# A change to a kernel

A Trainium2 kernel in raw Bass. Each change is traced through the code before it is run; then its result is given, and at the end why.

## The inputs

From the reference program:

~~~python
kernel_name = 'mk_vit_tower_cls_d1_tok_img768_r4_720362'
~~~

The reference program's inputs, by name, type and shape:

~~~text
x: float32 [16, 3, 96, 96]
cls_tok: float32 [1, 1, 192]
L0_tok_W_emb: float32 [768, 192]
L0_tok_b_emb: float32 [192]
L0_tok_pos_embedding: float32 [1, 37, 192]
L0_tok_cls_token: float32 [1, 1, 192]
L0_attn_qkv_w: float32 [576, 192]
L0_attn_out_w: float32 [192, 192]
L0_attn_anchor_q: float32 [1, 12, 192]
L0_attn_w_local: float32 []
L0_attn_w_stride: float32 []
L0_attn_w_global: float32 []
L0_ffn_Wg: float32 [192, 8]
L0_ffn_W1: float32 [8, 192, 768]
L0_ffn_b1: float32 [8, 768]
L0_ffn_W2: float32 [8, 768, 192]
L0_ffn_b2: float32 [8, 192]
~~~

## The kernel

This version passes the check below. Parts that the changes do not touch are left out, as marked.

~~~python
from contextlib import ExitStack
import numpy as np
import concourse.bass as bass
from concourse import mybir
F32 = mybir.dt.float32
F32R = mybir.dt.float32r
I32 = mybir.dt.int32
U32 = mybir.dt.uint32
ALU = mybir.AluOpType
ACT = mybir.ActivationFunctionType
AX = mybir.AxisListType
IMAGES = 16
CH, SIDE, PATCH = 3, 96, 16
GRID = SIDE // PATCH
D = 192
SEQ = GRID * GRID + 2
TOK = IMAGES * SEQ
PER = 3
GTOK = PER * SEQ
GROUPS = -(-IMAGES // PER)
HALF = D // 2
HEADS, HD = 12, 16
HH = HEADS // 2
ANCH = 12
HA = HH * ANCH
TW = 2 * HD
PAIRS = HALF // TW
WIN, STRIDE = 12, 3
KS = 4
KCH = CH * PATCH * PATCH // 128
E, DF = 8, 768
FCH = DF // 128
TOP = 2
SLOTS = 128
REGION = -(-TOK // SLOTS)
EXTRA = (TOP * TOK - 1) // SLOTS
TILES = E + EXTRA
EMPTY = E * REGION
ROW = D + 2
PASS = DF // 2
AHEAD = 4
WARM = 30
HEAD = 128
TAIL = D - HEAD
DIRECT = GROUPS - 3
REPEATS = ((0, 1, 2), (3, 4, 5), (6, 7))
# ... lines 47 to 52 stand in the diff
def group(g):
    n = min(PER, IMAGES - PER * g)
    return g * GTOK, n * SEQ, n
CONSTS = {
    "ident": (128, 128),
    "band": (GTOK + 1, GTOK),
    "blk": (HALF, HALF),
    "ablk": (HA, HALF),
    "vmask": (GTOK, 2 * PER),
    "strided": (GTOK, GTOK),
    "tri": (GTOK, E * E),
    "order": (GTOK, E),
    "before": (GTOK, GTOK),
    "region": (1, E),
    "number": (128, GROUPS + 1),
    "repeat": (SEQ, GTOK),
    "expert": (1, E),
    "full": (1, E * (REGION - 1)),
    "tile": (1, EXTRA * E),
}
OFF = {}
_at = 0
for _n, (_p, _c) in CONSTS.items():
    OFF[_n] = _at
    _at += _c
CONST_COLS = _at
def constants():
    c = np.zeros((128, CONST_COLS), np.float32)
    def put(name, a):
        p, n = CONSTS[name]
        c[:p, OFF[name]:OFF[name] + n] = a.reshape(p, n)
    put("ident", np.eye(128))
    j, s = np.arange(GTOK)[:, None], np.arange(GTOK)[None, :]
    same = j // SEQ == s // SEQ
    band = same & (j >= s - WIN // 2) & (j < s + WIN - WIN // 2)
    pos = np.arange(GTOK) % SEQ
# ... lines 89 to 101 left out
    put("region", e * REGION * SLOTS)
# ... lines 103 to 105 left out
    put("expert", e)
    put("full", e[:, None] * REGION * SLOTS + np.arange(1, REGION)[None, :] * SLOTS)
    put("tile", np.broadcast_to(np.arange(EXTRA)[:, None], (EXTRA, E)))
    return c
def build(nc, x, cls_tok, w_emb, b_emb, pos_emb, cls0, qkv_w, out_w, anchor_q, w_loc, w_str, w_glo,
          wg, w1, b1, w2, b2, consts, out):
    sent = nc.dram_tensor("sent", (EMPTY + 1, SLOTS, ROW), F32).ap()
    sums = nc.dram_tensor("sums", (TOK + SLOTS, D), F32).ap()
    halves = nc.dram_tensor("halves", (2, E, DF), F32).ap()
    with ExitStack() as ctx:
# ... lines 116 to 119 left out
        def sem(name):
            return ctx.enter_context(nc.semaphore(name))
        ps = [ctx.enter_context(nc.psum_tensor(f"ps{i}", [128, 512], F32)) for i in range(8)]
# ... lines 123 to 133 left out
        blank = sb("blank", [SLOTS, ROW])
# ... lines 135 to 137 left out
        own = sb("own", [1, E], I32)
# ... lines 139 to 146 left out
        both = sb("both", [GTOK, GROUPS, E])
# ... lines 148 to 157 left out
        pool(w2_ahead)("w2_ahead", [128, AHEAD, FCH, D])
# ... lines 159 to 205 left out
        w2s = sb("w2s", [128, E, FCH, D])
        w1hi = sb("w1hi", [128, E, 2, DF], F32R)
# ... lines 208 to 211 left out
        tiles = sb("tiles", [1, 4, E])
        ge = sb("ge", [1, 2, EXTRA, E])
        tabf = sb("tabf", [1, 2, EXTRA])
        tab = sb("tab", [1, 2, EXTRA], I32)
        xs = sb("xs", [SLOTS, NS, ROW + TAIL])
        xhi = sb("xhi", [128, 2, 2, SLOTS], F32R)
        xlo = sb("xlo", [128, 2, SLOTS], F32R)
        xend = sb("xend", [END, 2, SLOTS], F32R)
        hid = sb("hid", [SLOTS, DF])
        hidT = sb("hidT", [128, FCH, SLOTS])
        ys = sb("ys", [SLOTS, 2, D])
        def const(name):
            p, n = CONSTS[name]
            return cst[:p, OFF[name]:OFF[name] + n]
        ident = const("ident")
        blk = const("blk")
        ablk = const("ablk")
        band = const("band")
        vmask = const("vmask")
        tri = const("tri")
        strided = const("strided")
        before = const("before")
        ident_in = sem("ident_in")
        consts_in = sem("consts_in")
        x_in = [sem(f"x_in{c}") for c in range(CH)]
        wemb_in = sem("wemb_in")
        qkvw_in = sem("qkvw_in")
        outw_in = sem("outw_in")
        pos_in = sem("pos_in")
        anc_in = sem("anc_in")
        wv_in = sem("wv_in")
        wg_in = sem("wg_in")
        w1_in = sem("w1_in")
        b1_in = sem("b1_in")
        bias_out = sem("bias_out")
# ... lines 247 to 252 stand in the diff
        added = sem("added")
        xs_in = [sem(f"xs_in{i}") for i in range(NS)]
        out_done = sem("out_done")
        pe_patch_turned = sem("pe_patch_turned")
        pe_base = sem("pe_base")
        pe_weights_turned = sem("pe_weights_turned")
        pe_embedded = sem("pe_embedded")
        pe_xhat_turned = sem("pe_xhat_turned")
        pe_qk = sem("pe_qk")
        pe_v = sem("pe_v")
        pe_key_sums = sem("pe_key_sums")
        pe_keys_turned = sem("pe_keys_turned")
        pe_queries_turned = sem("pe_queries_turned")
        pe_on_anchors = sem("pe_on_anchors")
        pe_keys_values = sem("pe_keys_values")
        pe_scores = sem("pe_scores")
        pe_from_anchors = sem("pe_from_anchors")
        pe_heads = sem("pe_heads")
        pe_projected = sem("pe_projected")
        pe_x2_turned = sem("pe_x2_turned")
        pe_logits = sem("pe_logits")
        pe_places = sem("pe_places")
        pe_counts = sem("pe_counts")
        pe_combine_turned = sem("pe_combine_turned")
        pe_out_bias = sem("pe_out_bias")
        pe_tile_turned = sem("pe_tile_turned")
        pe_hidden = sem("pe_hidden")
        pe_hidden_turned = sem("pe_hidden_turned")
        pe_answers = sem("pe_answers")
        dv = sem("dv")
        dv_qx_zero = sem("dv_qx_zero")
        dv_eps = sem("dv_eps")
        dv_posb_zero = sem("dv_posb_zero")
        dv_class_zero = sem("dv_class_zero")
        dv_one = sem("dv_one")
# ... lines 288 to 301 left out
        dv_windows = sem("dv_windows")
        dv_h2 = sem("dv_h2")
        dv_x2 = sem("dv_x2")
        dv_top = sem("dv_top")
        dv_logits = sem("dv_logits")
        dv_places = sem("dv_places")
        dv_both = sem("dv_both")
        dv_row = sem("dv_row")
        dv_combine = sem("dv_combine")
        dv_count = sem("dv_count")
        dv_tab = sem("dv_tab")
        dv_first = sem("dv_first")
        dv_w1_low = sem("dv_w1_low")
        dv_x_low = sem("dv_x_low")
        dv_hidden = sem("dv_hidden")
        dv_hidden_turned = sem("dv_hidden_turned")
        ac_patch_rows = sem("ac_patch_rows")
        ac_patches = sem("ac_patches")
        ac_band_exp = sem("ac_band_exp")
        ac_anchor_exp = sem("ac_anchor_exp")
        ac_base = sem("ac_base")
        ac_root = sem("ac_root")
        ac_weights = sem("ac_weights")
        ac_anchor_sum = sem("ac_anchor_sum")
        ac_xhat_turned = sem("ac_xhat_turned")
        ac_exp = sem("ac_exp")
        ac_v = sem("ac_v")
        ac_keys_turned = sem("ac_keys_turned")
        ac_local_queries = sem("ac_local_queries")
        ac_strided_queries = sem("ac_strided_queries")
        ac_global_queries = sem("ac_global_queries")
        ac_from_anchors = sem("ac_from_anchors")
        ac_heads = sem("ac_heads")
        ac_x2_turned = sem("ac_x2_turned")
        ac_weight_exp = sem("ac_weight_exp")
# ... lines 337 to 342 stand in the diff
        gp = sem("gp")
        gp_anchors = sem("gp_anchors")
        gp_ktok_one = sem("gp_ktok_one")
        gp_blank = sem("gp_blank")
        gp_own = sem("gp_own")
        gp_route_zero = sem("gp_route_zero")
        gp_bias_split = sem("gp_bias_split")
        gp_vexp_zero = sem("gp_vexp_zero")
        gp_blocks_zero = sem("gp_blocks_zero")
        gp_masked_values = sem("gp_masked_values")
        gp_head_values = sem("gp_head_values")
        gp_row = sem("gp_row")
        block = ctx.enter_context(nc.Block())
        def patches_of(wh, k):
            return xT[:, k, :].rearrange("p (b s) -> p b s", s=SEQ)[:, :, 2:SEQ].rearrange(
                "p b (i w) -> p w i b", w=GRID)[:, 3 * wh:3 * wh + 3]
        def patch_rows(c, wh):
            return xr[:, 3 * wh:3 * wh + 3, c * PATCH:(c + 1) * PATCH, :]
        def image_rows(c, wh):
            return ximg[:, c, :, 3 * PATCH * wh:3 * PATCH * (wh + 1)].rearrange("p y (w x) -> p w y x", x=PATCH)
        def load_rows(engine, c, i):
            engine.dma_start(ximg[i * IMAGES:(i + 1) * IMAGES, c].rearrange("p y w -> p (y w)"),
                             x.rearrange("b c (i y) w -> c i b (y w)", y=PATCH)[c, i]).then_inc(x_in[c], 16)
        def turned(u):
            return ps[u % 4][:, 0:3 * ROWS].rearrange("p (w i b) -> p w i b", w=3, b=IMAGES)
        def own_columns(g, kind, imgs):
            return qx[:, g % 2, kind].rearrange("p i (b x) -> p i b x", x=GTOK + SEQ)[:, :, 0:imgs, 0:SEQ]
        def xhat_bank(g):
            return ps[7] if g >= 4 else ps[g % 2]
        def by_image(bank, n, imgs):
            return bank.rearrange("p (i t) -> p i t", i=2)[:, :, 0:n].rearrange("p i (b s) -> p i b s", s=SEQ)
        w1lo = w1s[:].bitcast(F32R)
        def patches_over(engine):
            engine.wait_ge(pe_patch_turned, 2 * KCH)
        def turning_over(engine):
            engine.wait_ge(pe_weights_turned, 6)
            engine.wait_ge(pe_base, 1)
        def embedding_over(engine):
            engine.wait_ge(pe_embedded, GROUPS)
        def attention_over(engine):
            engine.wait_ge(pe_heads, GROUPS)
        @block.sync
        def _(sp):
            for c in range(CH):
                if c == CH - 1:
                    sp.dma_start(wemb[:], w_emb.rearrange("(k p) c -> p k c", p=128)).then_inc(wemb_in, 16)
                for i in range(GRID):
                    if i % 3 < 2:
                        load_rows(sp, c, i)
            sp.dma_start(cst[:, 128:], consts[:, 128:]).then_inc(consts_in, 16)
            sp.wait_ge(dv_posb_zero, 1)
            sp.dma_start(posa[0:1, :], cls_tok.rearrange("a b d -> (a b) d")).then_inc(pos_in, 16)
            sp.dma_start(posa[1:SEQ, :], pos_emb[0]).then_inc(pos_in, 16)
            sp.dma_start(posb[1:2, :], cls0.rearrange("a b d -> (a b) d")).then_inc(pos_in, 16)
            sp.dma_start(posb[2:SEQ, :], b_emb.partition_broadcast(SEQ - 2)).then_inc(pos_in, 16)
            sp.dma_start(qkvw[:], qkv_w.rearrange("(r p) c -> p r c", p=HALF)).then_inc(qkvw_in, 16)
            sp.dma_start(outw[:], out_w.rearrange("(r p) c -> p r c", p=HALF)).then_inc(outw_in, 16)
            sp.dma_start(wgs[:], wg.rearrange("(i p) e -> p i e", p=HALF)).then_inc(wg_in, 16)
            sp.dma_start(b2s[:], b2).then_inc(wg_in, 16)
            sp.wait_ge(x_in[CH - 1], 16 * GRID)
            sp.wait_ge(wemb_in, 16)
            sp.dma_start(b1s[:], b1).then_inc(b1_in, 16)
            sp.dma_start(w1s[TAIL:END, :, 1, :], b1.partition_broadcast(END - TAIL)).then_inc(b1_in, 16)
            for e in range(0, E, 2):
                sp.dma_start(w1s[:, e:e + 2, 0], w1[e:e + 2, 0:HEAD].rearrange("e p f -> p e f")).then_inc(w1_in, 16)
                sp.dma_start(w1s[0:TAIL, e:e + 2, 1], w1[e:e + 2, HEAD:D].rearrange("e p f -> p e f")).then_inc(w1_in, 16)
            sp.wait_ge(gp_blank, 1)
            sp.dma_start(sent.rearrange("r p c -> p r c"),
# ... lines 411 to 417 stand in the diff
            sp.wait_ge(b1_in, 32)
            sp.dma_start(halves[0], b1hi[:].bitcast(F32)).then_inc(bias_out, 16)
            sp.dma_start(halves[1], b1lo[:].bitcast(F32)).then_inc(bias_out, 16)
            sp.wait_ge(bias_out, 32)
# ... lines 422 to 429 stand in the diff
                sp.dma_start(w1hi[TAIL:128, e, 1, :].bitcast(F32), w1hi[0:TAIL, e, 1, :].bitcast(F32)).then_inc(dup_in[batch], 16)
            for e in REPEATS[0]:
                repeat_high(e)
            sp.wait_ge(sent_in, 16 * TOP * GROUPS)
            def load_tile(j):
                if j < E:
                    source = sent[j * REGION]
                else:
                    place_of = sp.value_load(tab[0:1, 1, j - E:j - E + 1], min_val=0, max_val=EMPTY)
                    source = sent[bass.ds(place_of, 1)].rearrange("r p c -> (r p) c")
                sp.dma_start(xs[:, j % NS, 0:D], source[:, 0:D]).then_inc(xs_in[j % NS], 16)
                sp.dma_start(xs[:, j % NS, D:], source[:, HEAD:]).then_inc(xs_in[j % NS], 16)
            for j in range(NS):
                load_tile(j)
            for e in REPEATS[1]:
                repeat_high(e)
            for g in range(GROUPS):
# ... lines 447 to 452 stand in the diff
            for j in range(NS, TILES):
                sp.wait_ge(pe_tile_turned, j - NS + 1)
                sp.wait_ge(added, 16 * (j - NS + 1))
                load_tile(j)
            sp.wait_ge(added, 16 * TILES)
            flat = out.rearrange("b s d -> (b s) d")
            sp.dma_start(flat.rearrange("(q r) c -> q (r c)", q=IMAGES),
                         sums[0:TOK].rearrange("(q r) c -> q (r c)", q=IMAGES)).then_inc(out_done, 16)
            sp.wait_ge(out_done, 16)
        @block.tensor
        def _(pe):
            def hold_clock(bank, count):
                for _ in range(count):
                    pe.matmul(bank[:, 0:128], ones[:], ones[:], start=True, stop=True)
            def hold_clock_aside(bank, count):
                for _ in range(count):
                    pe.matmul(bank[96:128, 0:128], ones[:, 0:32], ones[:], start=True, stop=True)
            pe.wait_ge(dv_one, 1)
            hold_clock(ps[4], WARM)
            pe.wait_ge(ident_in, 16)
            def turn_patches(k):
                for wh in range(2):
                    u = 2 * k + wh
                    if wh:
                        pe.wait_ge(ac_patch_rows, k // 2 + 1)
                    else:
                        pe.wait_ge(dv_patch_rows, k // 2 + 1)
                    if u >= 4:
                        pe.wait_ge(ac_patches if wh else dv_patches, k - 1)
                    for w in range(3):
                        last = pe.transpose(ps[u % 4][:, w * ROWS:(w + 1) * ROWS],
                                            xr[:, 3 * wh + w, 8 * k:8 * k + 8, :].rearrange("p y x -> p (y x)"),
                                            ident[0:ROWS, 0:ROWS])
                    last.then_inc(pe_patch_turned, 1)
            def embed_part(g, k):
# ... lines 488 to 500 left out
            for k in range(KCH):
                turn_patches(k)
                if k == 1:
                    hold_clock(ps[4], 10)
                if k >= 2:
                    first_parts(k - 2)
                if k == 3:
                    hold_clock(ps[4], 4)
# ... lines 509 to 511 left out
            for k, part in enumerate((posa, posb)):
# ... lines 513 to 545 left out
            def xhat_turn(g):
# ... lines 547 to 551 left out
                elif g >= 2:
# ... lines 553 to 558 left out
            hold_clock(ps[1], 2)
            xhat_turn(0)
            hold_clock(ps[1], 2)
            def project_qkv(g):
# ... lines 563 to 569 left out
                elif g == 1:
# ... lines 571 to 716 left out
                pe.matmul(ps[4][0:n, 0:E], before[0:n, 0:n], both[0:n, g, :], start=True, stop=False)
                pe.matmul(ps[4][0:n, 0:E], ones[:, 0:n], run[:, g, :], start=False, stop=True).then_inc(pe_places, 1)
            def turn_combine(gs):
                pe.wait_ge(dv_combine, gs[-1] + 1)
                if gs[0] == 0:
                    pe.wait_ge(dv_keys_values, 2 * GROUPS)
                else:
                    pe.wait_ge(ac_combine_turned, 1)
                for g in gs:
                    n = group(g)[1]
                    last = pe.transpose(ps[5][0:E, (g - gs[0]) * GTOK:(g - gs[0]) * GTOK + n], comb[0:n, g, :], ident[0:n, 0:n])
                last.then_inc(pe_combine_turned, 1)
            def output_biases(gs):
                pe.wait_ge(ac_combine_turned, 1 if gs[0] == 0 else 2)
                if gs[0] == 0:
                    pe.wait_ge(dv_windows, 4 * GROUPS)
                    pe.wait_ge(ac_heads, GROUPS)
                else:
                    pe.wait_ge(dv_places, GROUPS)
                for g in gs:
                    t0, n, _ = group(g)
                    pe.matmul(ps[(6, 7, 4)[g // 2]][0:n, (g % 2) * 256:(g % 2) * 256 + D], cT[:, t0:t0 + n], b2s[:],
                              start=True, stop=True).then_inc(pe_out_bias, 1)
            for t in range(GROUPS + 5):
                if t == 3:
                    pe.wait_ge(wg_in, 32)
                if 0 <= t - 3 < GROUPS:
                    through_anchors(t - 3)
                for m in range(4):
                    if t == 3 and m == 2:
                        hold_clock_aside(ps[5], 10)
                    if t == GROUPS + 2:
                        if m == 0:
                            pe.wait_ge(ac_keys_turned, GROUPS)
                        hold_clock(ps[3], 3)
# ... lines 752 to 759 stand in the diff
                    if m == 0 and 0 <= t - 1 < GROUPS:
                        key_sums(t - 1)
                        turn_keys(t - 1)
                    if m == 0 and 1 <= t < 4:
                        xhat_turn(t + 1)
                    if m == 1 and 0 <= t - 2 < GROUPS:
                        turn_queries(t - 2)
                    if m == 1 and t == 3:
                        xhat_turn(5)
                    if m == 0 and t == GROUPS + 3:
                        hold_clock(ps[3], 3)
                    if m < 2 and 0 <= t - 4 < GROUPS:
                        outputs(t - 4, m)
                    if m == 0 and t == GROUPS + 3:
                        hold_clock(ps[3], 1)
# ... lines 775 to 799 stand in the diff
                    embed(t + 3)
                if t < GROUPS:
                    project_qkv(t)
                if t == 0:
                    turn_anchors()
# ... lines 805 to 845 stand in the diff
                    pe.wait_ge(dv_hidden_turned, j)
                for c in range(2):
                    pe.wait_ge(dv_hidden if c else ac_hidden, j + 1)
                    for k in range(3):
                        last = pe.transpose(ps[4 + c][:, k * 128:(k + 1) * 128],
                                            hid[:, (3 * c + k) * 128:(3 * c + k + 1) * 128], ident)
                    last.then_inc(pe_hidden_turned, 1)
            def answers(j, expert):
                if j >= 2:
                    pe.wait_ge(ac_answers, j - 1)
                pe.wait_ge(ac_hidden_turned, j + 1)
                pe.wait_ge(dv_hidden_turned, j + 1)
                for k in range(FCH):
                    last = pe.matmul(ps[6 + j % 2][:, 0:D], hidT[:, k, :],
# ... lines 860 to 871 stand in the diff
                    pe.wait_ge(dv_w1_low, j + 1)
# ... lines 873 to 887 stand in the diff
                    turn_tokens(j + 2)
                if j == 0:
                    pe.wait_ge(dv_first, GROUPS)
                if j < TILES:
                    turn_hidden(j)
        @block.vector
        def _(ve):
            links = [0]
            def link(ins):
                links[0] += 1
                ins.then_inc(dv, 1)
                ve.wait_ge(dv, links[0])
            ve.memset(ones[:], 1.0).then_inc(dv_one, 1)
            ve.memset(posb[0:1, :], 0.0).then_inc(dv_posb_zero, 1)
            ve.memset(xT[:].rearrange("p k (b s) -> p k b s", s=SEQ)[:, :, :, 0:2], 0.0).then_inc(dv_class_zero, 1)
            ve.memset(epsv[:], EPS_LN).then_inc(dv_eps, 1)
            ve.memset(minus[:], -1.0)
            ve.memset(xhT[HALF:HALF + 1, 0, :], 1.0)
            ve.memset(wT[HALF:HALF + 1, 0, 0:2 * D], 1.0).then_inc(dv_plus_one, 1)
            ve.memset(qx[:], 0.0).then_inc(dv_qx_zero, 1)
            ve.wait_ge(dv_class_zero, 1)
            def anchor_features():
                ve.wait_ge(anc_in, 32)
                ve.tensor_scalar(anc[1][:], anc[0][:], 0.0, None, ALU.min).then_inc(dv_anchors, 1)
                ve.wait_ge(ac_anchor_exp, 1)
                ve.scalar_tensor_tensor(anc[3][:], anc[0][:], 0.0, anc[2][:], ALU.max, ALU.add).then_inc(dv_anchors, 1)
            for c in range(CH):
                ve.wait_ge(x_in[c], 16 * GRID)
                ve.tensor_copy(patch_rows(c, 0), image_rows(c, 0)).then_inc(dv_patch_rows, 1)
                for k in (2 * c, 2 * c + 1):
                    ve.wait_ge(pe_patch_turned, 2 * k + 1)
                    ve.tensor_copy(patches_of(0, k), turned(2 * k)).then_inc(dv_patches, 1)
                if c == 1:
                    anchor_features()
            def blend_from_largest():
# ... lines 923 to 1000 left out
            def own_blocks(g, i):
# ... lines 1002 to 1007 left out
                for r in range(PAIRS):
                    c = slice(TW * r, TW * (r + 1))
# ... lines 1010 to 1157 left out
            attention_over(ve)
            link(ve.tensor_scalar(xend[TAIL:BIAS_LO], ones[TAIL:BIAS_LO, 0:2].unsqueeze(2).broadcast_to([BIAS_LO - TAIL, 2, SLOTS]),
                                  0.0, None, ALU.mult))
            for r in (TAIL, BIAS_LO):
                link(ve.tensor_copy(xend[r:r + 1], ones[r:r + 1, 0:2].unsqueeze(2).broadcast_to([1, 2, SLOTS])))
            def weights_low(e):
                ve.wait_ge(ac_w1_high, e + 1)
                ve.tensor_tensor(w1lo[:, e, 0], w1s[:, e, 0], w1hi[:, e, 0].bitcast(F32), ALU.subtract)
                ve.tensor_tensor(w1lo[0:TAIL, e, 1], w1s[0:TAIL, e, 1], w1hi[0:TAIL, e, 1].bitcast(F32),
                                 ALU.subtract).then_inc(dv_w1_low, 1)
            ve.wait_ge(pe_counts, 1)
            ve.tensor_copy(counts[:], ps[0][0:1, 0:E]).then_inc(dv_count, 1)
            ve.wait_ge(dv_count, 1)
            weights_low(0)
            weights_low(1)
            count, start, end, rest = (tiles[:, k, :] for k in range(4))
            link(ve.tensor_tensor(full[:], counts[:].unsqueeze(2).broadcast_to([1, E, REGION - 1]),
                                  const("full").rearrange("p (e r) -> p e r", e=E), ALU.is_gt))
            link(ve.tensor_reduce(count, full[:], AX.X, ALU.add))
            link(ve.tensor_tensor(ge[:, 0, 0:E, :], count.unsqueeze(1).broadcast_to([1, E, E]),
                                  tri[0:1].rearrange("p (a b) -> p a b", a=E), ALU.mult))
            link(ve.tensor_reduce(start, ge[:, 0, 0:E, :], AX.X, ALU.add))
            link(ve.tensor_tensor(end, start, count, ALU.add))
            link(ve.tensor_scalar(rest, count, -1.0, float(REGION), ALU.mult, ALU.add))
            number = const("tile").rearrange("p (j e) -> p j e", e=E)
            link(ve.tensor_tensor(ge[:, 0], number, end.unsqueeze(1).broadcast_to([1, EXTRA, E]), ALU.is_ge))
            link(ve.tensor_tensor(ge[:, 1], ge[:, 0], rest.unsqueeze(1).broadcast_to([1, EXTRA, E]), ALU.mult))
            link(ve.tensor_reduce(tabf[:], ge[:], AX.X, ALU.add))
            link(ve.tensor_tensor(tabf[:, 1, :], tabf[:, 1, :], number[:, :, 0], ALU.add))
            link(ve.tensor_scalar(tabf[:, 0, :], tabf[:, 0, :], float(E - 1), None, ALU.min))
            link(ve.tensor_scalar(tabf[:, 1, :], tabf[:, 1, :], 1.0, float(EMPTY), ALU.add, ALU.min))
            ve.tensor_copy(tab[:], tabf[:]).then_inc(dv_tab, 1)
            def tokens_low(j):
                ve.wait_ge(ac_x_high, j + 1)
                if j >= 2:
                    ve.wait_ge(pe_hidden, 2 * (j - 1))
# ... lines 1194 to 1206 stand in the diff
                    ve.wait_ge(pe_hidden_turned, 2 * j)
                ve.tensor_scalar(hid[:, PASS:DF], ps[3][:, 0:PASS], 0.0, None, ALU.max).then_inc(dv_hidden, 1)
                if j + 2 < TILES:
                    tokens_low(j + 2)
                ve.wait_ge(pe_hidden_turned, 2 * j + 2)
                if j >= 1:
                    ve.wait_ge(pe_answers, j)
                ve.tensor_copy(hidT[:, 3:6, :].rearrange("p k t -> p (k t)"), ps[5][:, 0:PASS]).then_inc(dv_hidden_turned, 1)
                if j + 2 < E:
                    weights_low(j + 2)
        @block.scalar
        def _(ac):
            ac.dma_start(cst[:, 0:128], consts[:, 0:128]).then_inc(ident_in, 16)
            for c in range(CH):
                for i in range(GRID):
                    if i % 3 == 2:
                        load_rows(ac, c, i)
            ac.wait_ge(dv_one, 1)
            ac.activation(lead[:], ones[0:1, 0:1], ACT.Exp)
            ac.wait_ge(dv_class_zero, 1)
            for c in range(CH):
                ac.wait_ge(x_in[c], 16 * GRID)
                ac.activation(patch_rows(c, 1), image_rows(c, 1), ACT.Copy).then_inc(ac_patch_rows, 1)
                for k in (2 * c, 2 * c + 1):
                    ac.wait_ge(pe_patch_turned, 2 * k + 2)
                    ac.activation(patches_of(1, k), turned(2 * k + 1), ACT.Copy).then_inc(ac_patches, 1)
                if c == 1:
                    ac.wait_ge(dv_anchors, 1)
                    ac.activation(anc[2][:], anc[1][:], ACT.Exp).then_inc(ac_anchor_exp, 1)
                    ac.activation(lead[:], ones[0:1, 0:1], ACT.Sqrt)
            ac.wait_ge(pe_base, 1)
            ac.activation(hbase[:], ps[5][0:GTOK, 0:D], ACT.Copy).then_inc(ac_base, 1)
            ac.wait_ge(dv_eps, 1)
            def root(g, layer):
                t0, n, _ = group(g)
                ac.wait_ge(dv_moments, GROUPS * layer + g + 1)
                ac.activation(rstd[0:n, g:g + 1], mv[0:n, g, 1:2], ACT.Sqrt, bias=epsv[0:n, :]).then_inc(ac_root, 1)
            def xhat_out(g):
                t0, n, _ = group(g)
                ac.wait_ge(pe_xhat_turned, g + 1)
                ac.activation(xhT[0:HALF, :, t0:t0 + n],
                              xhat_bank(g)[0:HALF, 0:2 * GTOK].rearrange("p (i t) -> p i t", i=2)[:, :, 0:n],
                              ACT.Copy).then_inc(ac_xhat_turned, 1)
            def weights_out(m):
                i, r3 = m // 2, m % 2
                ac.wait_ge(pe_weights_turned, m + 1)
                ac.activation(wT[0:HALF, i, 288 * r3:288 * (r3 + 1)], ps[2 + m][0:HALF, 0:288], ACT.Copy).then_inc(ac_weights, 1)
# ... lines 1254 to 1262 left out
            def anchors_out():
                ac.wait_ge(pe_weights_turned, 5)
                ac.activation(woT[:].rearrange("p i c -> p (i c)"), ps[4][0:HALF, 0:2 * D], ACT.Copy).then_inc(ac_weights, 1)
                ac.wait_ge(pe_weights_turned, 6)
                ac.activation(aqs[:], ps[5][0:GTOK, 160:160 + D], ACT.Copy).then_inc(ac_anchor_sum, 1)
                ac.activation(aq[:].rearrange("p i c -> p (i c)"), ps[5][0:HALF, 0:2 * HA], ACT.Copy).then_inc(ac_weights, 1)
            def heads_out(g):
# ... lines 1270 to 1273 left out
                ac.activation(oT[:, g % 2, :, 0:n],
                              ps[7][0:HALF, 0:2 * GTOK].rearrange("p (i t) -> p i t", i=2)[:, :, 0:n], ACT.Copy).then_inc(ac_heads, 1)
            def spread(g):
# ... lines 1277 to 1281 left out
                for hh in range(HH):
                    ins = ac.activation(qlb[:, g % 2, :, hh, 0:n], turned_q, ACT.Copy, scale=blk[:, hh * HD:hh * HD + 1])
# ... lines 1284 to 1286 left out
                ac.activation(own_columns(g, 0, imgs), by_image(ps[2][0:HALF, 2 * GTOK:4 * GTOK], n, imgs), ACT.Copy).then_inc(ac_strided_queries, 1)
# ... lines 1288 to 1290 left out
                ac.activation(qgT[:, g % 2, :, 0:n],
                              ps[1][0:HALF, 0:2 * GTOK].rearrange("p (i t) -> p i t", i=2)[:, :, 0:n], ACT.Copy).then_inc(ac_global_queries, 1)
# ... lines 1293 to 1297 left out
            def x2_out(g):
# ... lines 1299 to 1302 left out
                ac.activation(x2T[:, g % 2, :, 0:n],
                              ps[1][0:HALF, 0:2 * GTOK].rearrange("p (i t) -> p i t", i=2)[:, :, 0:n],
                              ACT.Copy).then_inc(ac_x2_turned, 1)
            ac.wait_ge(dv_qx_zero, 1)
            patches_over(ac)
            def combine_out(c):
                lo, hi = 4 * c * GTOK, (4 * GTOK, TOK)[c]
                ac.wait_ge(pe_combine_turned, c + 1)
                ac.activation(cT[:, lo:hi], ps[5][0:E, 0:hi - lo], ACT.Copy).then_inc(ac_combine_turned, 1)
            def weights_high(e):
                ac.activation(w1hi[:, e, 0], w1s[:, e, 0], ACT.Copy)
                ac.activation(w1hi[0:TAIL, e, 1], w1s[0:TAIL, e, 1], ACT.Copy).then_inc(ac_w1_high, 1)
            for t in range(GROUPS + 5):
                if 0 <= t - 1 < GROUPS:
# ... lines 1317 to 1320 left out
                    ac.activation(kT[:, (t - 1) % 3, :, 0:n],
                                  ps[3][0:HALF, 0:2 * GTOK].rearrange("p (i t) -> p i t", i=2)[:, :, 0:n], ACT.Copy).then_inc(ac_keys_turned, 1)
# ... lines 1323 to 1333 left out
                if t == GROUPS + 3:
# ... lines 1335 to 1337 left out
                    weight(GROUPS - 2)
                    root(GROUPS - 1, 1)
                    combine_out(0)
                    x2_out(GROUPS - 1)
                    weight(GROUPS - 1)
                if 0 <= t - 5 < GROUPS - 2:
                    x2_out(t - 5)
                if 0 <= t - 3 < GROUPS:
                    g = t - 3
                    t0, n, imgs = group(g)
                    ac.wait_ge(pe_from_anchors, g + 1)
                    if g >= 2:
                        ac.wait_ge(pe_heads, g - 1)
                    ac.activation(own_columns(g, 1, imgs), by_image(ps[0][0:HALF, 0:2 * GTOK], n, imgs), ACT.Copy).then_inc(ac_from_anchors, 1)
                if 0 <= t - 6 < GROUPS - 3:
                    weight(t - 6)
                if t < GROUPS:
                    t0, n, _ = group(t)
                    ac.wait_ge(pe_qk, t + 1)
                    if t >= 1:
                        ac.wait_ge(dv_features, t)
                    ac.activation(qkexp[0:n, :], ps[2][0:n, 0:2 * D], ACT.Exp, bias=minus[0:n, :]).then_inc(ac_exp, 1)
                    ac.wait_ge(pe_v, t + 1)
                    if t >= 3:
                        ac.wait_ge(gp_head_values, 2 * (t - 2))
                    ac.activation(vtok[0:n, t % 3, :], ps[3][0:n, 0:D], ACT.Copy).then_inc(ac_v, 1)
                if t == 0:
                    anchors_out()
                    xhat_out(1)
                    root(2, 0)
                    turning_over(ac)
                if t + 3 < GROUPS:
                    root(t + 3, 0)
                if 0 <= t - 4 < GROUPS - 1:
                    root(t - 4, 1)
# ... lines 1373 to 1385 stand in the diff
                    ac.wait_ge(added, 16 * (j - 1))
# ... lines 1387 to 1393 stand in the diff
                ac.wait_ge(pe_hidden, 2 * j + 1)
                if j >= 1:
                    ac.wait_ge(pe_hidden_turned, 2 * j - 1)
                ac.activation(hid[:, 0:PASS], ps[2][:, 0:PASS], ACT.Relu).then_inc(ac_hidden, 1)
                if j >= 1:
                    weigh(j - 1)
                if j + 2 < TILES:
                    tokens_high(j + 2)
                if j + 6 < E:
                    weights_high(j + 6)
                ac.wait_ge(pe_hidden_turned, 2 * j + 1)
                if j >= 1:
                    ac.wait_ge(pe_answers, j)
                ac.activation(hidT[:, 0:3, :].rearrange("p k t -> p (k t)"), ps[4][:, 0:PASS], ACT.Copy).then_inc(ac_hidden_turned, 1)
            weigh(TILES - 1)
        @block.gpsimd
        def _(po):
            linked = {}
            for k, w in enumerate((w_loc, w_str, w_glo)):
                po.dma_start(wv[:, k:k + 1], w.partition_broadcast(GTOK)).then_inc(wv_in, 16)
            for i in range(2):
                po.dma_start(anc[0][:, i, :], anchor_q.rearrange("o a (b d) -> (o a b) d", d=HD)[i * HA:(i + 1) * HA, :]).then_inc(anc_in, 16)
            def link(ins, signal=gp):
                linked[id(signal)] = linked.get(id(signal), 0) + 1
                ins.then_inc(signal, 1)
                po.wait_ge(signal, linked[id(signal)])
            po.wait_ge(dv_anchors, 2)
            po.wait_ge(consts_in, 16)
            for i in range(2):
                link(po.tensor_tensor(aqT[:, i], anc[3][:, i, :].unsqueeze(1).broadcast_to([HA, HH, HD]),
                                      ablk.rearrange("p (a d) -> p a d", d=HD), ALU.mult), gp_anchors)
            link(po.memset(ktok[96:GTOK + 1], 1.0), gp_ktok_one)
            link(po.memset(blank[:, 0:D + 1], 0.0))
            link(po.tensor_copy(blank[:, D + 1:ROW].bitcast(U32), const("number")[:, GROUPS:GROUPS + 1]), gp_blank)
            link(po.tensor_copy(own[:], const("expert")), gp_own)
# ... lines 1429 to 1484 left out
            for j in range(TILES):
# ... lines 1486 to 1488 left out
                po.indirect_dma_start(sums, bass.IndirectOffsetOnAxis(ap=xs[:, j % NS, D + TAIL + 1:].bitcast(U32), axis=0),
# ... lines 1490 to 1509 left out
~~~

## The check

Each version is built for the chip and then run in the instruction-level simulator with its race detector on. The run must end, and the outputs must be finite and agree with the reference within bounds. A version can fail by a data race, a semaphore race, a deadlock, NaN or inf, wrong values, a read of memory that it has not written, or a refusal by the build. The simulator fills memory that was never written with NaN and refuses most reads of bytes that still belong to an earlier tile. The race detector takes semaphore waits and drains, with what follows from them, as order. Queue order serves between TensorE's matmuls and transposes, except in the row-tile case below; on another engine it does not order a compute instruction's write after an earlier compute instruction's read, whatever the distance. It also counts as data races, when nothing orders them, two engines on one PSUM bank and 32-partition quadrant, reads included; two matmuls from different row tiles of one tiling mode into one bank and quadrant; and two Pool instructions in which different Q7 cores both read or both write the same 16 partitions, the cores being counted from each operand's start partition. A wait on an engine's compute instruction covers its earlier compute instructions. Most reads of SBUF or PSUM bytes last written under another tensor's name are refused, padding included.

## Change 1, to the kernel above

~~~diff
--- before.py
+++ after.py
@@ -47,6 +47,7 @@
 BIAS_LO = 96
 END = BIAS_LO + 1
 NS = 6
+FIXED = 4
 EPS_LN = 1e-5
 EPS_DEN = 1e-6
 ROWS = IMAGES * GRID
@@ -247,6 +248,7 @@
         bias_in = sem("bias_in")
         dup_in = [sem(f"dup_in{i}") for i in range(len(REPEATS))]
         w2_in = sem("w2_in")
+        w2_late = sem("w2_late")
         sent_blank = sem("sent_blank")
         sent_in = sem("sent_in")
         sums_in = sem("sums_in")
@@ -337,6 +339,7 @@
         ac_combine_turned = sem("ac_combine_turned")
         ac_w1_high = sem("ac_w1_high")
         ac_x_high = sem("ac_x_high")
+        ac_x_end = sem("ac_x_end")
         ac_hidden = sem("ac_hidden")
         ac_hidden_turned = sem("ac_hidden_turned")
         ac_answers = sem("ac_answers")
@@ -411,7 +414,7 @@
                          blank[:].unsqueeze(1).broadcast_to([SLOTS, EMPTY + 1, ROW])).then_inc(sent_blank, 16)
             sp.dma_start(sums[TOK:], blank[:, 0:D]).then_inc(sums_in, 16)
             def load_w2(e):
-                sp.dma_start(w2s[:, e], w2[e].rearrange("(k p) c -> p k c", p=128)).then_inc(w2_in, 16)
+                sp.dma_start(w2s[:, e], w2[e].rearrange("(k p) c -> p k c", p=128)).then_inc(w2_in if e < AHEAD else w2_late, 16)
             for e in range(AHEAD):
                 load_w2(e)
             sp.wait_ge(gp_bias_split, 2)
@@ -422,8 +425,6 @@
             sp.dma_start(w1s[TAIL:TAIL + 1, :, 1, :], halves[0:1]).then_inc(bias_in, 16)
             sp.dma_start(w1s[BIAS_LO:END, :, 1, :], halves[1:2]).then_inc(bias_in, 16)
             attention_over(sp)
-            for e in range(AHEAD, E):
-                load_w2(e)
             def repeat_high(e):
                 sp.wait_ge(ac_w1_high, e + 1)
                 batch = [e in b for b in REPEATS].index(True)
@@ -447,6 +448,8 @@
                 t0, n, _ = group(g)
                 sp.wait_ge(dv_first, g + 1)
                 sp.dma_start(sums[t0:t0 + n, :], first[0:n, g, :]).then_inc(sums_in, 16)
+            for e in range(AHEAD, E):
+                load_w2(e)
             for e in REPEATS[2]:
                 repeat_high(e)
             sp.wait_ge(dv_tab, 1)
@@ -752,8 +755,6 @@
                     if 0 <= t - 3 < GROUPS:
                         if m % 2 == 0:
                             keys_values(t - 3, m // 2)
-                        elif t < GROUPS + 2:
-                            hold_clock_aside(ps[5], 3)
                         scores(t - 3, m)
                     if m == 0 and t == 2:
                         hold_clock(ps[5], 4)
@@ -775,25 +776,18 @@
                         x2_turn(GROUPS - 2)
                         hold_clock(ps[3], 3)
                         places(GROUPS - 3)
-                    if m == 2 and t == GROUPS + 4:
-                        hold_clock(ps[3], 8)
                     if m == 2:
                         if 0 <= t - 3 < GROUPS:
                             from_anchors(t - 3)
                         if t - 5 == GROUPS - 1 or 0 <= t - 5 < GROUPS - 2:
                             x2_turn(t - 5)
-                if t >= GROUPS + 3:
-                    hold_clock(ps[3], 1)
                 if 0 <= t - 5 < GROUPS:
                     logits(t - 5)
-                if t == GROUPS + 3:
-                    hold_clock(ps[3], 1)
                 if 0 <= t - 6 < GROUPS - 3:
                     places(t - 6)
                 if 0 <= t - 4 < GROUPS:
                     project_out(t - 4)
                 if t == GROUPS + 3:
-                    hold_clock(ps[3], 2)
                     places(GROUPS - 2)
                     turn_combine(range(4))
                 if 1 <= t < GROUPS - 3:
@@ -805,41 +799,42 @@
                     xhat_turn(1)
                     embed(2)
                     embed(3)
-            hold_clock(ps[3], 6)
             places(GROUPS - 1)
             pe.wait_ge(dv_both, 2 * GROUPS)
             pe.matmul(ps[0][0:1, 0:E], ones[:, 0:1], run[:, GROUPS, :], start=True, stop=True).then_inc(pe_counts, 1)
             output_biases(range(4))
             turn_combine(range(4, GROUPS))
-            hold_clock(ps[3], 3)
             output_biases(range(4, GROUPS))
-            hold_clock(ps[3], 26)
             def turn_tokens(j):
                 pe.wait_ge(xs_in[j % NS], 32 * (j // NS + 1))
                 if j >= 2:
                     pe.wait_ge(dv_x_low, j - 1)
+                    pe.wait_ge(ac_x_end, j - 1)
                 pe.transpose(ps[j % 2][:, 0:SLOTS], xs[:, j % NS, 0:HEAD], ident)
                 pe.transpose(ps[j % 2][:, SLOTS:2 * SLOTS],
                              xs[:, j % NS, HEAD:D + TAIL],
                              ident).then_inc(pe_tile_turned, 1)
             def of_expert(weights, expert):
                 return weights[:, bass.ds(expert, 1)].rearrange("p e f -> p (e f)")
-            def hidden(j, expert):
-                pe.wait_ge(ac_x_high, j + 1)
-                pe.wait_ge(dv_x_low, j + 1)
-                for c in range(2):
-                    if j >= 1:
-                        pe.wait_ge(dv_hidden if c else ac_hidden, j)
-                    cols = slice(c * PASS, (c + 1) * PASS)
-                    products = ((xhi[:, j % 2, 0, :], w1hi[:, :, 0, cols]),
-                                (xlo[:, j % 2, :], w1hi[:, :, 0, cols]),
-                                (xhi[:, j % 2, 0, :], w1lo[:, :, 0, cols]),
-                                (xhi[:, j % 2, 1, :], w1hi[:, :, 1, cols]),
-                                (xend[:, j % 2, :], w1lo[0:END, :, 1, cols]))
-                    for n, (xx, ww) in enumerate(products):
-                        last = pe.matmul(ps[2 + c][:, 0:PASS], xx, of_expert(ww, expert),
-                                         start=(n == 0), stop=(n == len(products) - 1))
-                    last.then_inc(pe_hidden, 1)
+            def hidden(j, expert, c):
+                if c == 0:
+                    pe.wait_ge(ac_x_high, j + 1)
+                if j >= 1:
+                    pe.wait_ge(dv_hidden if c else ac_hidden, j)
+                cols = slice(c * PASS, (c + 1) * PASS)
+                products = ((xhi[:, j % 2, 0, :], w1hi[:, :, 0, cols]),
+                            (xhi[:, j % 2, 0, :], w1lo[:, :, 0, cols]),
+                            (xend[:, j % 2, :], w1lo[0:END, :, 1, cols]),
+                            (xlo[:, j % 2, :], w1hi[:, :, 0, cols]),
+                            (xhi[:, j % 2, 1, :], w1hi[:, :, 1, cols]))
+                for n, (xx, ww) in enumerate(products):
+                    if c == 0 and n == 2:
+                        pe.wait_ge(ac_x_end, j + 1)
+                    if c == 0 and n == 3:
+                        pe.wait_ge(dv_x_low, j + 1)
+                    last = pe.matmul(ps[2 + c][:, 0:PASS], xx, of_expert(ww, expert),
+                                     start=(n == 0), stop=(n == len(products) - 1))
+                last.then_inc(pe_hidden, 1)
             def turn_hidden(j):
                 if j >= 1:
                     pe.wait_ge(ac_hidden_turned, j)
@@ -860,12 +855,13 @@
                                      of_expert(w2s[:, :, k, :], expert),
                                      start=(k == 0), stop=(k == FCH - 1))
                 last.then_inc(pe_answers, 1)
+            pe.wait_ge(gp_own, 1)
+            experts = {}
+            for j in range(FIXED):
+                experts[j] = pe.value_load(own[0:1, j:j + 1], min_val=0, max_val=E - 1)
             pe.wait_ge(dv_count, 1)
             turn_tokens(0)
-            turn_tokens(1)
-            pe.wait_ge(gp_own, 1)
             pe.wait_ge(bias_in, 32)
-            experts = {}
             for j in range(TILES + 1):
                 if j < E:
                     pe.wait_ge(ac_w1_high, j + 1)
@@ -873,15 +869,21 @@
                     for batch, repeated in enumerate(REPEATS):
                         if j == repeated[0]:
                             pe.wait_ge(dup_in[batch], 16 * len(repeated))
-                    experts[j] = pe.value_load(own[0:1, j:j + 1], min_val=0, max_val=E - 1)
+                    if j >= FIXED:
+                        experts[j] = pe.value_load(own[0:1, j:j + 1], min_val=0, max_val=E - 1)
                 elif j < TILES:
                     if j == E:
                         pe.wait_ge(dv_tab, 1)
                     experts[j] = pe.value_load(tab[0:1, 0, j - E:j - E + 1], min_val=0, max_val=E - 1)
                 if j < TILES:
-                    hidden(j, experts[j])
+                    hidden(j, experts[j], 0)
+                    if j == 0:
+                        turn_tokens(1)
+                    hidden(j, experts[j], 1)
                 if j == 1:
-                    pe.wait_ge(w2_in, 16 * E)
+                    pe.wait_ge(w2_in, 16 * AHEAD)
+                if j == AHEAD + 1:
+                    pe.wait_ge(w2_late, 16 * (E - AHEAD))
                 if j >= 1:
                     answers(j - 1, experts[j - 1])
                 if j + 2 < TILES:
@@ -1194,13 +1196,15 @@
                 ve.tensor_tensor(xlo[:, j % 2, :], ps[j % 2][:, 0:SLOTS], xhi[:, j % 2, 0].bitcast(F32), ALU.subtract)
                 ve.tensor_tensor(xhi[TAIL:128, j % 2, 1, :], ps[j % 2][TAIL:128, SLOTS:2 * SLOTS],
                                  xhi[TAIL:128, j % 2, 1].bitcast(F32), ALU.subtract).then_inc(dv_x_low, 1)
-            tokens_low(0)
-            tokens_low(1)
-            for g in range(GROUPS):
+            def first_sum(g):
                 t0, n, _ = group(g)
                 ve.wait_ge(pe_out_bias, 2 * (g // 2) + 2)
                 ve.tensor_tensor(first[0:n, g, :], ps[(6, 7, 4)[g // 2]][0:n, (g % 2) * 256:(g % 2) * 256 + D],
                                  h[0:n, g, :], ALU.add).then_inc(dv_first, 1)
+            for g in range(GROUPS):
+                first_sum(g)
+            tokens_low(0)
+            tokens_low(1)
             for j in range(TILES):
                 ve.wait_ge(pe_hidden, 2 * j + 2)
                 if j >= 1:
@@ -1373,13 +1377,15 @@
                 if t >= GROUPS + 3:
                     weights_high(t - GROUPS - 2)
             weights_high(3)
+            combine_out(1)
             weights_high(4)
             def tokens_high(j):
                 ac.wait_ge(pe_tile_turned, j + 1)
                 if j >= 2:
                     ac.wait_ge(pe_hidden, 2 * (j - 1))
-                ac.activation(xhi[:, j % 2], ps[j % 2][:, 0:2 * SLOTS].rearrange("p (i t) -> p i t", i=2), ACT.Copy)
-                ac.activation(xend[0:TAIL, j % 2, :], ps[j % 2][0:TAIL, SLOTS:2 * SLOTS], ACT.Copy).then_inc(ac_x_high, 1)
+                ac.activation(xhi[:, j % 2], ps[j % 2][:, 0:2 * SLOTS].rearrange("p (i t) -> p i t", i=2),
+                              ACT.Copy).then_inc(ac_x_high, 1)
+                ac.activation(xend[0:TAIL, j % 2, :], ps[j % 2][0:TAIL, SLOTS:2 * SLOTS], ACT.Copy).then_inc(ac_x_end, 1)
             def weigh(j):
                 ac.wait_ge(pe_answers, j + 1)
                 if j >= 2:
@@ -1387,7 +1393,6 @@
                 ac.activation(ys[:, j % 2, :], ps[6 + j % 2][:, 0:D], ACT.Copy,
                               scale=xs[:, j % NS, D + TAIL:D + TAIL + 1]).then_inc(ac_answers, 1)
             weights_high(5)
-            combine_out(1)
             tokens_high(0)
             tokens_high(1)
             for j in range(TILES):
~~~

### Trace

1. The diff, hunk by hunk.
- `FIXED = 4`; new semaphores `w2_late` and `ac_x_end`.
- `load_w2`: experts 4..7 increment `w2_late`; those loads move from after `attention_over(sp)` to after the `sums` stores.
- TensorE warm-ups removed: `hold_clock_aside(ps[5], 3)` and several `hold_clock(ps[3], ..)`.
- `turn_tokens` gains `ac_x_end >= j - 1` (banks ps[0], ps[1]).
- `hidden` is split by `c`, its products are reordered and its waits spread (`xhi`, `xlo`, `xend`, ps[2], ps[3]).
- Four `value_load`s of `own` are hoisted; `turn_tokens(1)` moves between `hidden(0, .., 0)` and `hidden(0, .., 1)`.
- The `w2_in` wait becomes 64; `w2_late >= 64` at j = 5.
- VectorE: the `first` sums (ps[6], ps[7], ps[4]) move ahead of `tokens_low(0)` and `tokens_low(1)`.
- ScalarE: `combine_out(1)` moves ahead of `weights_high(4)`; `ac_x_high` moves to the first activation of `tokens_high`, `ac_x_end` goes on the second.

2. Numbers. SEQ = 38, TOK = 608, GROUPS = 6, EXTRA = 1215 // 128 = 9, TILES = 17, TAIL = 64, END = 97, PASS = 384.

3. w2 semaphores. Four loads give `w2_in` = 64 and four give `w2_late` = 64; both waits take the full count, so no partial sum meets them. `answers(0..3)` read experts 0..3 behind the wait at j = 1. `answers(4)` is issued at j = 5, after the `w2_late` wait. Late loads stay after `attention_over(sp)`. They now need `dv_first >= 6`, which depends on `pe_out_bias`, raised before the expert loop. No cycle here.

4. Removed warm-ups. None of the removed lines carries a wait; `pe.wait_ge(ac_keys_turned, GROUPS)` stays. Removing writes to ps[3] and ps[5] removes accesses and adds none.

5. The consumers of `ac_x_high`. The lines:
- `ac.activation(xhi[:, j % 2], ps[j % 2][:, 0:2 * SLOTS]..., ACT.Copy).then_inc(ac_x_high, 1)`
- `ac.activation(xend[0:TAIL, j % 2, :], ps[j % 2][0:TAIL, SLOTS:2 * SLOTS], ACT.Copy).then_inc(ac_x_end, 1)`

TensorE waits on it in `hidden`, and VectorE in `tokens_low`: `ve.wait_ge(ac_x_high, j + 1)`. Before the change, the increment sat on the second activation, so a wait covered both reads of the bank. It now covers only the first.

6. Does VectorE touch the bank while the second activation reads it? For j = 0 the second activation reads ps[0], partitions 0..63, columns 128..255, which are quadrants 0 and 1. After `ac_x_high >= 1`, VectorE issues `ve.tensor_tensor(xlo[:, j % 2, :], ps[j % 2][:, 0:SLOTS], xhi[:, j % 2, 0].bitcast(F32), ALU.subtract)`, reading ps[0], partitions 0..127, columns 0..127. Quadrants 0 and 1 of bank 0 are common to both. The Trainium skill, "PSUM — Partial Sum Buffer", states that two engines on one bank and quadrant collide, a ScalarE read with a VectorE read included, even at disjoint columns; the check counts the same as a data race.

7. What could order them? `tokens_low` is printed whole: its waits are `ac_x_high >= j + 1` and, for j >= 2, `pe_hidden >= 2 * (j - 1)`. `ac_x_end` is waited on only by TensorE. Before `tokens_low(0)`, VectorE now waits in `first_sum` for `pe_out_bias` up to 6. That count is raised by `output_biases(range(4, GROUPS))`, which TensorE issues before `turn_tokens(0)`, and the second activation follows `pe_tile_turned >= 1`. So `pe_out_bias` carries no knowledge of it. In the other direction, ScalarE has no wait between its two activations, so the second is not after VectorE's read either. The pair on ps[0] is unordered at j = 0.

8. Later trips. j = 1 repeats this on ps[1] with `ac_x_high >= 2`. For j = 2, `pe_hidden >= 2` follows `hidden(0)`, which waited for `ac_x_end >= 1`, the activation of tile 0, not tile 2. The preceding `pe_hidden_turned >= 2j` and `pe_hidden >= 2j + 2` in the loop belong to tiles two back. At j = 16, `pe_hidden >= 30` covers `ac_x_end >= 15` only, while 17 is needed. Every tile has the conflict. The second VectorE instruction reads partitions 64..127 only and shares no quadrant with the `xend` read.

9. `hidden`, c = 0. Products 0 and 1 read `xhi[.., 0, :]` after `ac_x_high >= j + 1`. Product 2 reads `xend` after `ac_x_end >= j + 1`; rows 64..96 come from the earlier VectorE setup, ordered by `dv_w1_low >= j + 1`. Products 3 and 4 read `xlo` and `xhi[.., 1, :]` after `dv_x_low >= j + 1`. VectorE writes `xhi[64:128, j % 2, 1]`, disjoint from the half read by products 0 and 1. `start` is on n = 0 and `stop` on n = 4, so the sum holds the same five terms. This part closes.

10. Reuse of ps[j % 2] by `turn_tokens(j)`. At j = 2 it waits `dv_x_low >= 1` and `ac_x_end >= 1`, so both readers of tile 0 are finished. Overwrites of `xhi`, `xend` and `xlo` for tile j wait `pe_hidden >= 2 * (j - 1)`, both halves of tile j − 2.

11. Moved `turn_tokens(1)`. It writes ps[1] between two closed groups on ps[2] and ps[3], later than before. `tokens_high(1)` and `tokens_low(1)` wait on it; `hidden(0, .., 0)` needs only `tokens_high(0)`, `tokens_low(0)` and `weights_low(0)`, which come earlier on their queues. No deadlock. With the 26 warm-up matmuls gone, the wait before `turn_tokens(0)` is still `dv_count >= 1`, which covers the read of ps[0].

12. Moved `combine_out(1)`. It waits `pe_combine_turned >= 2`, from `turn_combine(range(4, GROUPS))`, which needs `dv_combine >= 6` and `ac_combine_turned >= 1`; `combine_out(0)` and `weight(5)` are earlier on ScalarE. `weights_high(4)` behind it feeds only later steps. ps[5] is unchanged in its guards.

13. `first_sum` earlier. It reads ps[6], ps[7], ps[4] after `pe_out_bias` 2, 4, 6; TensorE's `dv_first >= 6` before `turn_hidden(0)` remains. The bank 4 write waits `dv_places >= 6` as before.

14. Hoisted `value_load`s follow `pe.wait_ge(gp_own, 1)`. Four registers are now live together; how many the builder allows, the Trainium skill does not say, and nothing printed shows a refusal.

15. Weighing. Semaphore counts, product order and queue cycles close. One fault follows from printed lines and does not depend on the schedule: ScalarE's `xend` copy and VectorE's `xlo` subtraction read the same bank in quadrants 0 and 1 with no wait between them, first on ps[0] at tile 0. A build refusal over registers is only a remote possibility. The forecast is a data race.

Verdict before the run: it fails with a data race (chance of passing: 4 in 100).

### Result

The version failed with a data race.

~~~text
PsumBankConflict: PSUM bank conflict (core 0): DVE READ(ps0) and the earlier Activation READ(ps0) both use PSUM bank 0, partitions 0-31, and nothing orders them: the earlier instruction is Activation instruction #152 and engine DVE is only synchronized with Activation instructions through #151.
Prior Instruction I-4418 : ACT Activation out=[dt.float32r@xend_set:[[256, 64], [1, 128]]] in=[dt.float32@ps0_set+128:[[512, 64], [1, 128]], 0, 1, 0] func=ActivationFunctionType.Copy  update:S[ac_x_end]++1
Current Instruction I-3945 : DVE TensorTensor wait:S[ac_x_high]>=1 out=[dt.float32r@xlo_set:[[256, 128], [1, 128]]] in=[dt.float32@ps0_set:[[512, 128], [1, 128]], dt.float32@xhi_set:[[512, 128], [1, 128]]] op=AluOpType.subtract 
~~~

## Trying a fix

Steps 6 and 7 already found it: Activation #152, the `xend` copy that raises `ac_x_end`, reads `ps0`, and DVE's `xlo` subtraction, waiting only on `ac_x_high` >= 1, reaches #151. `tokens_low` has to wait for `ac_x_end` at `j + 1`, which covers both copies.

~~~diff
--- before.py
+++ after.py
@@ -1191,5 +1191,5 @@
             ve.tensor_copy(tab[:], tabf[:]).then_inc(dv_tab, 1)
             def tokens_low(j):
-                ve.wait_ge(ac_x_high, j + 1)
+                ve.wait_ge(ac_x_end, j + 1)
                 if j >= 2:
                     ve.wait_ge(pe_hidden, 2 * (j - 1))
~~~

VectorE now starts on `ps[j % 2]` after both ScalarE reads of tile j, on every tile. The `xend` copy has no wait of its own, so no cycle arises, and TensorE keeps its early start through `ac_x_high`. Both semaphores rise once per tile on one engine, so counts agree. The remaining risk is a second fault hidden behind this one, for example around left-out lines or the reordered loads; that seems small. Chance of passing: 90 in 100.

The patched version passed the check.

The run confirms the patched version passes under the simulator's race detector; it was not run on a chip. The patch cures the fault: the bank's two readers are now ordered on every tile. It gives up the overlap of the `xend` copy with VectorE's second subtraction, which shares no quadrant with it. TensorE's `ac_x_end >= j - 1` in `turn_tokens` becomes needless, since `dv_x_low` now follows `ac_x_end`.

## Why change 1 failed

The Trainium skill, "PSUM — Partial Sum Buffer", gives the rule: two engines must not access one bank and quadrant unordered, reads and disjoint columns included. Before the change the increment of `ac_x_high` sat on the second activation of `tokens_high`, so VectorE's wait covered both ScalarE reads.

A chip can be harmed: that page reports `PSUM_COLLISION`, status 1004 and mostly wrong data for colliding readers when the accesses overlap.

The trace in hindsight. Steps 5 to 7 decided it. A slip in step 8: "belong to tiles two back" holds for `pe_hidden >= 2j + 2`, but `pe_hidden_turned >= 2j` covers `turn_hidden(j - 1)`, three tiles behind tile j + 2; the finding stands.

Step 11's "needs only" is too short: before `hidden(0, .., 0)` TensorE also waits on `bias_in >= 32`, `ac_w1_high >= 1` and `dup_in[0] >= 48`; none of these depends on `turn_tokens(1)`, so no deadlock follows. For step 12, `weight(5)` earlier on ScalarE is printed, but what raises `dv_combine` is left out, as are the increments of `dv_places` in step 13, of `dv_both` behind step 11's `dv_count` and of `gp_bias_split` ahead of `bias_in`; the patched version's pass shows no deadlock there.

The register doubt of step 14 is settled: the build accepted the four hoisted `value_load`s. The same conflict on later tiles was not reported, the run stopping at tile 0; the patched version has none of them.

To carry over. When an increment moves to an earlier instruction of a pair, list every engine that waits on that semaphore and check whether the later instruction still touches what the waiter then accesses with no other wait to order the two. In PSUM a shared bank and quadrant on two engines is enough, two reads at disjoint columns included; in SBUF, for compute instructions of two engines, it takes shared bytes that at least one of them writes.
